# A change to a kernel

A Trainium2 kernel in Tile for eight cores. Each change is traced through the code before it is run; then its result is given, and at the end why.

## The inputs

From the reference program:

~~~python
kernel_name = 'mk_hybrid_d1_jaxref_r8_71bbf6'
~~~

The reference program's inputs, by name, type and shape, before any split over the cores:

~~~text
L0_attn_a_in_features: bfloat16 [8, 512, 128]
L0_attn_a_w_q: bfloat16 [1024, 128]
L0_attn_a_w_k: bfloat16 [1024, 128]
L0_attn_a_w_v: bfloat16 [1024, 128]
L0_attn_a_w_o: bfloat16 [128, 1024]
L0_attn_b_Wq: bfloat16 [16, 128, 64]
L0_attn_b_Wk: bfloat16 [16, 128, 64]
L0_attn_b_Wv: bfloat16 [16, 128, 64]
L0_attn_b_Wo: bfloat16 [1024, 128]
L0_attn_b_gamma: bfloat16 [128]
L0_attn_b_beta: bfloat16 [128]
L0_ffn_Win: bfloat16 [128, 64]
L0_ffn_bin_: bfloat16 [64]
L0_ffn_W1: bfloat16 [64, 16]
L0_ffn_b1: bfloat16 [64, 16]
L0_ffn_W2: bfloat16 [64, 16]
L0_ffn_b2: bfloat16 [64]
L0_ffn_Wout: bfloat16 [64, 128]
L0_ffn_bout: bfloat16 [128]
~~~

## The kernel

This version passes the check below.

~~~python
import heapq
from concourse import bass, mybir
F32 = mybir.dt.float32
BF16 = mybir.dt.bfloat16
ACT = mybir.ActivationFunctionType
ALU = mybir.AluOpType
ENG = mybir.EngineType
AX = mybir.AxisListType.X
def input_shard_spec():
    cores = ("core_a", "core_b", "hbm")
    return {
        "L0_attn_a_in_features": (cores, None, None),
        "L0_attn_b_Wq": (cores, None, None),
        "L0_attn_b_Wk": (cores, None, None),
    }
PE_COL = 0.53
WINDOW = 250
POOL_RSTD = ("l3_2", "l3_3", "y0", "y1", "l4_0", "l4_1")
TUNE = {}
LAT = {"PE": 190, "DVE": 130, "ACT": 150, "POOL": 170, "DMA": 0}
def c_pe(cols, n=1):
    return {"PE": max(cols * PE_COL, 27.0 * n)}
def dve_ps(n):
    return 66 + n / 0.96
def act_ps(n):
    return 51 + 0.833 * n
class Op:
    __slots__ = ("cost", "fn", "reads", "writes", "take", "give", "bias", "deps", "succ", "prio", "eng", "end", "idx", "start", "after", "name", "ready0", "rdy", "rank")
    def __init__(self, name, cost, fn, reads, writes, take, give, bias, ready0):
        self.name, self.cost, self.fn, self.reads, self.writes = name, cost, fn, reads, writes
        self.take, self.give, self.bias, self.ready0 = take, give, bias, ready0
        self.deps, self.succ, self.after = set(), [], set()
class Plan:
    def __init__(self):
        self.ops = []
    def op(self, name, cost, fn, r=(), w=(), take=None, give=None, bias=0.0, ready=0.0):
        o = Op(name, cost, fn, tuple(r), tuple(w), take, give, bias, ready)
        self.ops.append(o)
        return o
    def schedule(self, slots, caps):
        last_w, readers = {}, {}
        for i, o in enumerate(self.ops):
            o.idx = i
            for k in o.reads:
                if k in last_w:
                    o.deps.add(last_w[k])
                readers.setdefault(k, []).append(o)
            for k in o.writes:
                if k in last_w:
                    o.deps.add(last_w[k])
                for q in readers.pop(k, ()):
                    if q is not o:
                        o.deps.add(q)
                last_w[k] = o
            o.deps.discard(o)
            for d in o.deps:
                d.succ.append(o)
        for o in reversed(self.ops):
            c = min(o.cost.values())
            o.prio = c + max([s.prio + 160 for s in o.succ], default=0.0)
            o.rank = o.bias + TUNE.get(o.idx, 0) - o.prio
            o.rdy = None
        free = {kind: [(0.0, s) for s in ids] for kind, ids in slots.items()}
        last_give = {}
        held, place = {}, {}
        count = {}
        tfree = {"PE": 0.0, "DVE": 0.0, "ACT": 0.0, "POOL": 0.0, "DMA": 0.0}
        pend = {o.idx: len(o.deps) for o in self.ops}
        avail = [o for o in self.ops if not o.deps]
        order = []
        left = len(self.ops)
        while left:
            cand = []
            for o in avail:
                base = o.ready0
                slot = None
                if o.take:
                    tag, kind = o.take
                    grp = tag.split(".", 1)[0]
                    cap = caps.get(grp)
                    if not free[kind] or (cap and count.get(grp, 0) >= cap):
                        continue
                    slot = min(free[kind])
                    base = max(base, slot[0])
                if o.rdy is None:
                    o.rdy = [(e, c, max([d.end + (0 if d.eng == e and e in ("PE", "POOL") else LAT[d.eng]) for d in o.deps], default=0.0)) for e, c in o.cost.items()]
                end, t, e, c = min([(max(base, r, tfree[e]) + c, max(base, r, tfree[e]), e, c) for e, c, r in o.rdy])
                cand.append((t, o.rank, o, e, c, slot))
            assert cand, "stuck"
            t0 = min(cand, key=lambda q: (q[0], q[1]))
            t, _, o, e, c, slot = min((q for q in cand if q[3] == t0[3] and q[0] <= t0[0] + max(min(WINDOW, 0.5 * t0[4]), 0.35 * t0[4])), key=lambda q: (q[1], q[0]))
            o.start, o.end, o.eng = t, t + c, e
            tfree[e] = t + c
            if o.take:
                tag, kind = o.take
                free[kind].remove(slot)
                held[tag] = (kind, slot[1])
                place[tag] = slot[1]
                if slot[1] in last_give:
                    o.after.add(last_give[slot[1]])
                g = tag.split(".")[0]
                count[g] = count.get(g, 0) + 1
            if o.give:
                kind, s = held.pop(o.give)
                free[kind].append((o.end + 60, s))
                last_give[s] = o
                count[o.give.split(".")[0]] -= 1
            order.append((t, o, e))
            avail.remove(o)
            left -= 1
            for s in o.succ:
                pend[s.idx] -= 1
                if not pend[s.idx]:
                    avail.append(s)
        return order, place, max(o.end for o in self.ops)
    def emission(self, order):
        queues = {e: [] for e in ("DMA", "ACT", "DVE", "POOL", "PE")}
        n = 0
        for _, o, e in order:
            queues[e].append(o)
            n += 1
        done, pos, out = set(), {e: 0 for e in queues}, []
        while len(out) < n:
            for e, q in queues.items():
                if pos[e] < len(q) and all(d.idx in done for d in q[pos[e]].deps | q[pos[e]].after):
                    o = q[pos[e]]
                    pos[e] += 1
                    done.add(o.idx)
                    out.append(o)
                    break
            else:
                raise AssertionError("no order")
        return out
class Slots:
    def __init__(self):
        self.tiles, self.place = {}, {}
    def __call__(self, tag):
        return self.tiles[self.place[tag]]
def kernel(tc, ins, outs):
    nc = tc.nc
    x_in = ins["L0_attn_a_in_features"]
    out = outs[0]
    plan, ps = Plan(), Slots()
    op = plan.op
    V, A, G, T = nc.vector, nc.scalar, nc.gpsimd, nc.tensor
    with (
        tc.sbuf_pool(name="const", bufs=1) as cp,
        tc.psum_pool(name="ps", bufs=1) as pp,
    ):
        def sb(name, shape, dt=BF16):
            return cp.tile(shape, dt, name=name)
        for i in range(8):
            ps.tiles["M%d" % i] = pp.tile([128, 512], F32, name="psM%d" % i)
        ff = lambda n: ins["L0_ffn_" + n]
        x0 = sb("x0", [128, 4, 128])
        wqa, wka, wva = (sb(n, [128, 8, 128]) for n in ("wqa", "wka", "wva"))
        woa = sb("woa", [128, 1024])
        wqb, wkb = sb("wqb", [128, 2, 64]), sb("wkb", [128, 2, 64])
        win1, w1bc = sb("win1", [128, 64]), sb("w1bc", [128, 1024])
        wout, wout2 = sb("wout", [64, 128]), sb("wout2", [128, 128])
        w2, win0 = sb("w2", [128, 8]), sb("win0", [128, 64])
        w1n, b1n, wbn = (sb(n, [64, 16]) for n in ("w1n", "b1n", "wbn"))
        binc_, binc, b2, bout = sb("binc_", [64, 1]), sb("binc", [64, 1], F32), sb("b2", [64, 1]), sb("bout", [1, 128])
        wvb, wob = sb("wvb", [128, 16, 64]), sb("wob", [128, 8, 128])
        gam, bet = sb("gam", [128, 128]), sb("bet", [128, 128])
        sy, sc = nc.sync.dma_start, nc.scalar.dma_start
        wv3 = lambda n: ins["L0_attn_a_w_" + n][:, :].rearrange("(p c) i -> p c i", p=128)
        hde = lambda n: ins["L0_attn_b_W" + n][:, :, :].rearrange("h d e -> d h e")
        sy(out=x0[:], in_=x_in[0].rearrange("(t p) d -> p t d", p=128))
        sc(out=wqb[:], in_=hde("q"))
        sy(out=wkb[:], in_=hde("k"))
        sc(out=wqa[:], in_=wv3("q"))
        sy(out=wka[:], in_=wv3("k"))
        sc(out=woa[:], in_=ins["L0_attn_a_w_o"][:, :])
        nc.scalar.preload_act_table_set("natural_log_exp_and_others")
        sy(out=w1n[:], in_=ff("W1")[:, :])
        sy(out=b1n[:], in_=ff("b1")[:, :])
        sy(out=binc_[:], in_=ff("bin_")[:].unsqueeze(1))
        sy(out=win1[:], in_=ff("Win")[:, :])
        sy(out=win0[:], in_=ff("Win")[0, :].partition_broadcast(128))
        sy(out=wva[:], in_=wv3("v"))
        sy(out=w1bc[1:128], in_=ff("W1")[:, :].rearrange("m h -> (m h)").partition_broadcast(127))
        ident = sb("ident", [128, 128])
        dummy = sb("dummy", [128, 512])
        epst = sb("epst", [128, 2], F32)
        vb = sb("vb", [128, 4, 132])
        va = sb("va", [128, 4, 16, 65])
        one1, one_col = sb("one1", [1, 128]), sb("one_col", [128, 1])
        V.memset(one_col[:], 1.0)
        V.memset(ident[:], 1.0)
        V.memset(dummy[:], 0.0)
        G.affine_select(ident[:], ident[:], pattern=[[1, 128]], compare_op=ALU.is_equal, fill=0.0, base=0, channel_multiplier=-1)
        tri = sb("tri", [128, 128])
        V.memset(tri[:], 1.0)
        G.affine_select(tri[:], tri[:], pattern=[[1, 128]], compare_op=ALU.is_ge, fill=0.0, base=0, channel_multiplier=-1)
        dup = sb("dup", [64, 64, 2])
        V.tensor_copy(dup[:], ident[0:64, 0:64].unsqueeze(2).to_broadcast([64, 64, 2]))
        mhalf = sb("mhalf", [128, 2], F32)
        G.memset(mhalf[:], -0.5)
        V.memset(epst[:, 0:1], 1e-5)
        V.memset(epst[:, 1:2], 1e-3)
        V.memset(vb[:, :, 128:129], 1.0)
        V.memset(va[:, :, :, 64:65], 1.0)
        V.memset(one1[:], 1.0)
        G.tensor_copy(binc[:], binc_[:])
        G.tensor_scalar(wbn[:], w1n[:], binc[:], None, ALU.mult)
        G.tensor_tensor(wbn[:], wbn[:], b1n[:], ALU.add)
        sy(out=w1bc[0:1, :], in_=wbn[:])
        sy(out=wout[:], in_=ff("Wout")[:, :])
        sy(out=w2[:], in_=ff("W2")[:, :].rearrange("m (k c) -> (m k) c", k=2))
        sy(out=b2[:], in_=ff("b2")[:].unsqueeze(1))
        sy(out=bout[:], in_=ff("bout")[:].unsqueeze(0))
        sy(out=wvb[:], in_=hde("v"))
        sy(out=bet[:], in_=ins["L0_attn_b_beta"][:].partition_broadcast(128))
        sy(out=wob[:], in_=ins["L0_attn_b_Wo"][:, :].rearrange("(c p) d -> p c d", p=128))
        sy(out=gam[:], in_=ins["L0_attn_b_gamma"][:].partition_broadcast(128))
        xnT1, tq = sb("xnT1", [128, 512]), sb("tq", [128, 512])
        x1, x2, x3 = (sb(n, [128, 4, 128], F32) for n in ("x1", "x2", "x3"))
        x4 = sb("x4", [128, 514])
        X4 = [0, 128, 256, 386]
        lsum = sb("lsum", [128, 68], F32)
        xn3 = sb("xn3", [128, 4, 128])
        xnT2, xnT3, xnT4 = (sb(n, [128, 512]) for n in ("xnT2", "xnT3", "xnT4"))
        x2b = sb("x2b", [128, 4, 128], F32)
        ah = sb("ah", [128, 16, 128])
        amat, bmat = sb("amat", [128, 128]), sb("bmat", [128, 128])
        woT = sb("woT", [128, 8, 128])
        w2o, winc = sb("w2o", [128, 8, 128]), sb("winc", [128, 8, 64, 2])
        cb = sb("cb", [128, 128], F32)
        wind = sb("wind", [128, 64])
        w2s, g0 = sb("w2s", [128, 8], F32), sb("g0", [64, 128])
        def cols(t):
            return slice(t * 128, t * 128 + 128)
        def bf(tag, n):
            return ps(tag)[:, 0 : (n + 1) // 2].bitcast(BF16)
        def evac(name, tag, dst, src, n, r, w, bias=0.0, give=True, eng=("DVE", "ACT"), half=False):
            cost = {}
            if "DVE" in eng:
                cost["DVE"] = dve_ps(n / 2 if half else n)
            if "ACT" in eng:
                cost["ACT"] = act_ps(n)
            op(name, cost, lambda e: (V.tensor_copy if e == "DVE" else A.copy)(dst(), src()), r, w, give=tag if give else None, bias=bias)
        def ln(name, x, xk, ts, which=0, bias=0.0, bf_src=False, xn=None, xnT=None, one=False, pool=False):
            n = len(ts)
            st, mv = sb("st_" + name, [128, n, 6], F32), sb("mv_" + name, [128, n, 2], F32)
            lg, rs = sb("lg_" + name, [128, n], F32), sb("rs_" + name, [128, n], F32)
            k = lambda s: s + "_" + name
            for j, t in enumerate(ts):
                op(k("stats"), {"DVE": 202}, lambda e, j=j, t=t: V.bn_stats(st[:, j, :], x[:, t, :]), [xk(t)], [k("st%d" % j)], bias=bias, ready=2850 if bf_src else 0)
                op(k("aggr"), {"DVE": 75}, lambda e, j=j: V.bn_aggr(mv[:, j, :], st[:, j, :]), [k("st%d" % j)], [k("mv%d" % j)], bias=bias)
            mk, eps = [k("mv%d" % j) for j in range(n)], (1e-5, 1e-3)[which]
            if pool:
                def f(e):
                    G.tensor_scalar(lg[:], mv[:, :, 1], eps, None, ALU.add)
                    G.tensor_tensor(rs[:], lg[:], mhalf[:, 0:n], ALU.pow)
                op(k("rs"), {"POOL": 445 + 160 * n}, f, mk, [k("rs")], bias=bias)
            else:
                op(k("ln"), {"ACT": 188}, lambda e: A.activation(lg[:], mv[:, :, 1], ACT.Ln, bias=epst[:, which : which + 1]), mk, [k("lg")], bias=bias)
                op(k("rs"), {"ACT": 95}, lambda e: A.activation(rs[:], lg[:], ACT.Exp, scale=-0.5), [k("lg")], [k("rs")], bias=bias)
            if xnT is None:
                return mv, rs
            first = 0
            if xn is None:
                xn, first = sb("xn_" + name, [128, n, 128]), ts[0]
            f0 = 0
            if one:
                f0 = 1
                for t in ts:
                    G.memset(xn[:, t - first, 0:1], 1.0)
            tag = "mm." + k("pt")
            for j, t in enumerate(ts):
                op(k("xn"), {"DVE": 225} if bf_src else {"DVE": 257, "POOL": 760}, lambda e, j=j, t=t: (G if e == "POOL" else V).tensor_scalar(xn[:, t - first, f0:], x[:, t, f0:], mv[:, j, 0:1], rs[:, j : j + 1], ALU.subtract, ALU.mult),
                   [xk(t), k("mv%d" % j), k("rs")], [k("xn%d" % t)], bias=bias)
            for j, t in enumerate(ts):
                op(k("tr"), c_pe(128), lambda e, j=j, t=t: T.transpose(bf(tag, n * 128)[:, cols(j)], xn[:, t - first, :], ident[:]), [k("xn%d" % t)] + [k("pt0")] * (j > 0), [k("pt%d" % j)], take=(tag, "M") if j == 0 else None, bias=bias)
            evac(k("xnT"), tag, lambda: xnT[:, ts[0] * 128 : (ts[-1] + 1) * 128], lambda: bf(tag, n * 128), n * 128, [k("pt%d" % j) for j in range(n)], [k("xnT%d" % t) for t in ts], bias=bias, half=True)
        SAFE = 76.0
        ones_f = sb("ones_f", [128, 128], F32)
        G.memset(ones_f[:], 1.0)
        def gate(name, a, ak, scale, gt, value, bias):
            C, D, acc = sb("C_" + name, [128, 128]), sb("D_" + name, [128, 128]), sb("acc_" + name, [128, 1], F32)
            k = lambda q: q + "_g" + name
            tags = ["mm." + k(q) for q in ("pc", "pd", "pe")]
            op(k("pc"), c_pe(128), lambda e: T.matmul(ps(tags[0])[:, :128], lhsT=a, rhs=a, start=True, stop=True), [ak], [k("pc")], take=(tags[0], "M"), bias=bias)
            evac(k("C"), tags[0], lambda: C[:], lambda: ps(tags[0])[:, :128], 128, [k("pc")], [k("C")], bias=bias)
            op(k("pd"), c_pe(128), lambda e: T.matmul(ps(tags[1])[:, :128], lhsT=C[:], rhs=C[:], start=True, stop=True), [k("C")], [k("pd")], take=(tags[1], "M"), bias=bias)
            op(k("acc"), {"ACT": 250}, lambda e: A.activation(D[:], ps(tags[1])[:, :128], ACT.Square, accum_out=acc[:]), [k("pd")], [k("acc")], give=tags[1], bias=bias)
            op(k("pe"), {"PE": 130}, lambda e: T.matmul(ps(tags[2])[:, 0:1], lhsT=ones_f[:], rhs=acc[:], start=True, stop=True), [k("acc")], [k("pe")], take=(tags[2], "M"), bias=bias)
            op(k("gate"), {"DVE": 70}, lambda e: V.tensor_scalar(gt, ps(tags[2])[:, 0:1], (SAFE / (128.0 * scale)) ** 8, value, ALU.is_le, ALU.mult), [k("pe")], [k("gate")], give=tags[2], bias=bias)
            return k("gate")
        gates = sb("gates", [128, 3], F32)
        def fold_a():
            def f(e):
                for c in range(8):
                    T.matmul(ps("mm.pa")[:, :128], lhsT=wqa[:, c, :], rhs=wka[:, c, :], start=c == 0, stop=c == 7)
            op("pa", c_pe(1024), f, [], ["pa"], take=("mm.pa", "M"), ready=4900)
            evac("amat", "mm.pa", lambda: amat[:], lambda: ps("mm.pa")[:, :128], 128, ["pa"], ["amat"])
            gate("a", amat[:], "amat", 1.0 / 32.0, gates[:, 0:1], 1.0 / 32.0, 0.0)
        def fold_v():
            wov = woa[:].rearrange("o (p c) -> o p c", c=8)
            def f(e):
                for c in range(8):
                    T.transpose(bf("mm.pw", 1024)[:, cols(c)], wov[:, :, c], ident[:])
            op("pw", c_pe(1024), f, [], ["pw"], take=("mm.pw", "M"), ready=6100)
            evac("woT", "mm.pw", lambda: woT[:].rearrange("p c j -> p (c j)"), lambda: bf("mm.pw", 1024), 1024, ["pw"], ["woT"], half=True)
            def f2(e):
                for c in range(8):
                    T.matmul(ps("mm.pb")[:, :128], lhsT=wva[:, c, :], rhs=woT[:, c, :], start=c == 0, stop=c == 7)
            op("pb", c_pe(1024), f2, ["woT"], ["pb"], take=("mm.pb", "M"), ready=6500)
            evac("bmat", "mm.pb", lambda: bmat[:], lambda: ps("mm.pb")[:, :128], 128, ["pb"], ["bmat"])
        ahm, ahg = sb("ahm", [128, 2, 128]), sb("ahg", [128, 2, 128])
        def fold_b(bias):
            for src, nme in ((wqb, "wqT"), (wkb, "wkT")):
                dst = sb(nme, [128, 128])
                tag = "mm." + nme
                op("tr_" + nme, c_pe(128), lambda e, tag=tag, src=src: T.transpose(bf(tag, 128), src[:].rearrange("p h e -> p (h e)"), ident[:]), [], ["p" + nme], take=(tag, "M"), bias=bias, ready=3400)
                evac(nme, tag, lambda dst=dst: dst[:], lambda tag=tag: bf(tag, 128), 128, ["p" + nme], [nme], bias=bias, half=True)
                if nme == "wqT":
                    wqT = dst
                else:
                    wkT = dst
            for h in range(2):
                r = slice(64 * h, 64 * h + 64)
                tag = "mm.pah%d" % h
                op("pah", c_pe(128), lambda e, r=r, tag=tag: T.matmul(ps(tag)[:, :128], lhsT=wqT[r, :], rhs=wkT[r, :], start=True, stop=True), ["wqT", "wkT"], ["pah%d" % h], take=(tag, "M"), bias=bias)
                evac("ahm", tag, lambda h=h: ahm[:, h, :], lambda tag=tag: ps(tag)[:, :128], 128, ["pah%d" % h], ["ahm%d" % h], bias=bias)
                gk = gate("b%d" % h, ahm[:, h, :], "ahm%d" % h, 0.125, gates[:, 1 + h : 2 + h], 1.0, bias)
                op("ahg", {"DVE": 170, "ACT": 300}, lambda e, h=h: V.tensor_scalar(ahg[:, h, :], ahm[:, h, :], gates[:, 1 + h : 2 + h], None, ALU.mult) if e == "DVE" else A.mul(ahg[:, h, :], ahm[:, h, :], gates[:, 1 + h : 2 + h]), ["ahm%d" % h, gk], ["ahg%d" % h], bias=bias)
            def f(e):
                with tc.collective(replica_groups=[list(range(8))], shared_outs=[ah[:]], sems=1) as cc:
                    (recv,) = cc.sems
                    cc.remote_dma_broadcast_einops(ah[:].rearrange("p (r h) j -> p r (h j)", r=8), ahg[:].rearrange("p h j -> p (h j)"), remote_sem=recv, repeat="R p f -> S p R f")
                    cc.wait_inc(recv, 16, acquire=[ah[:]])
            op("send_ah", {"POOL": 500}, f, ["ahg0", "ahg1"], ["ahs"], bias=bias)
            op("recv_ah", {"DMA": 2300}, lambda e: None, ["ahs"], ["ah"], bias=bias)
        def ffn_weights(bias):
            rd = 9000
            op("wind", {"DVE": 100}, lambda e: V.tensor_tensor(wind[:], win1[:], win0[:], ALU.subtract), [], ["wind"], bias=bias, ready=6500)
            op("wind0", {"DVE": 80}, lambda e: V.memset(wind[0:1, :], 1.0), ["wind"], ["wind"], bias=bias)
            for i in range(2):
                ms = slice(32 * i, 32 * i + 32)
                op("winc", {"DVE": 600, "POOL": 1230}, lambda e, i=i, ms=ms: (V if e == "DVE" else G).tensor_tensor(winc[:, :, ms, :], wind[:, ms].unsqueeze(1).unsqueeze(3).to_broadcast([128, 8, 32, 2]), w1bc[:, 512 * i : 512 * i + 512].rearrange("p (m k c) -> p c m k", k=2, c=8), ALU.mult), ["wind"], ["winc%d" % i], bias=bias, ready=9700)
            op("w2s", {"DVE": 70}, lambda e: V.tensor_copy(w2s[:], w2[:]), [], ["w2s"], bias=bias, ready=10200)
            op("pwo", c_pe(128), lambda e: T.matmul(ps("mm.pwo")[:, :128], lhsT=dup[:].rearrange("p m k -> p (m k)"), rhs=wout[:], start=True, stop=True), [], ["pwo"], take=("mm.pwo", "M"), bias=bias, ready=9700)
            evac("wout2", "mm.pwo", lambda: wout2[:], lambda: ps("mm.pwo")[:, :128], 128, ["pwo"], ["wout2"], bias=bias)
            op("w2o", {"POOL": 1850}, lambda e: (V if e == "DVE" else G).tensor_tensor(w2o[:], wout2[:].unsqueeze(1).to_broadcast([128, 8, 128]), w2s[:].unsqueeze(2).to_broadcast([128, 8, 128]), ALU.mult), ["w2s", "wout2"], ["w2o"], bias=bias)
            op("g0", {"DVE": 135}, lambda e: V.tensor_scalar(g0[:], b2[:].to_broadcast([64, 128]), 1.0, None, ALU.mult), [], ["g0"], bias=bias, ready=10400)
            def f(e):
                T.matmul(ps("mm.pcb")[:, :128], lhsT=g0[:], rhs=wout[:], start=True, stop=False)
                T.matmul(ps("mm.pcb")[:, :128], lhsT=one1[:], rhs=bout[:], start=False, stop=True)
            op("pcb", c_pe(256), f, ["g0"], ["pcb"], take=("mm.pcb", "M"), bias=bias)
            evac("cb", "mm.pcb", lambda: cb[:], lambda: ps("mm.pcb")[:, :128], 128, ["pcb"], ["cb"], bias=bias)
        xcs = [sb("xc%d" % t, [128, 128], F32) for t in range(4)]
        hs = [sb("h%d" % t, [128, 8, 128]) for t in range(4)]
        def ffn(name, x, xk, xnT, xnk, t, dst, dk, bias=0.0):
            k = lambda s: s + "_" + name
            xc, h = xcs[t], hs[t]
            op(k("xc"), {"POOL": 409}, lambda e: G.tensor_tensor(xc[:], x[:, t, :], cb[:], ALU.add), [xk, "cb"], [k("xc")], bias=bias + 600)
            tu = ["mm." + k("u%d" % i) for i in range(2)]
            def fu(e, i):
                for c in range(4 * i, 4 * i + 4):
                    T.matmul(ps(tu[i])[:, cols(c - 4 * i)], lhsT=winc[:, c].rearrange("p m k -> p (m k)"), rhs=xnT[:, cols(t)], start=True, stop=True)
            def f2(e):
                for c in range(8):
                    T.matmul(ps("mm." + k("pf"))[:, :128], lhsT=h[:, c, :], rhs=w2o[:, c, :], start=c == 0, stop=c == 7)
            hv = lambda c0, c1: h[:, c0:c1, :].rearrange("p c q -> p (c q)")
            op(k("u0"), c_pe(512), lambda e: fu(e, 0), [xnk, "winc0", "winc1"], [k("u0")], take=(tu[0], "M"), bias=bias)
            op(k("u1"), c_pe(512), lambda e: fu(e, 1), [xnk, "winc0", "winc1"], [k("u1")], take=(tu[1], "M"), bias=bias)
            def relu(i):
                def f(e):
                    if e == "DVE":
                        V.tensor_scalar(hv(4 * i, 4 * i + 4), ps(tu[i])[:], 0.0, None, ALU.max)
                    else:
                        A.activation(hv(4 * i, 4 * i + 4), ps(tu[i])[:], ACT.Relu)
                op(k("h%d" % i), {"DVE": 598, "ACT": 478}, f, [k("u%d" % i)], [k("h%d" % i)], give=tu[i], bias=bias)
            relu(0)
            relu(1)
            op(k("pf"), c_pe(1024), f2, [k("h0"), k("h1"), "w2o"], [k("pf")], take=("mm." + k("pf"), "M"), bias=bias)
            op(k("dst"), {"DVE": 200}, lambda e: V.tensor_tensor(dst, ps("mm." + k("pf"))[:, :128], xc[:], ALU.add), [k("pf"), k("xc")], [dk], give="mm." + k("pf"), bias=bias)
        def proj_a(ts):
            n = len(ts)
            cs = slice(ts[0] * 128, (ts[-1] + 1) * 128)
            xk = ["xnT%d_l1_%d" % (t, ts[0]) for t in ts]
            q, v = "mm.ptq%d" % ts[0], "mm.pvb%d" % ts[0]
            op("ptq", c_pe(n * 128), lambda e: T.matmul(ps(q)[:, : n * 128], lhsT=amat[:], rhs=xnT1[:, cs], start=True, stop=True), xk + ["amat"], [q], take=(q, "M"))
            evac("tq", q, lambda: tq[:, cs], lambda: ps(q)[:, : n * 128], n * 128, [q], ["tq%d" % t for t in ts])
            def f(e):
                for j, t in enumerate(ts):
                    T.matmul(ps(v)[:, cols(j)], lhsT=xnT1[:, cols(t)], rhs=bmat[:], start=True, stop=True)
            op("pvb", c_pe(n * 128), f, xk + ["bmat"], [v], take=(v, "M"))
            evac("vb", v, lambda: vb[:, ts[0] : ts[0] + n, 0:128], lambda: ps(v)[:, : n * 128].rearrange("p (t j) -> p t j", j=128), n * 128, [v], ["vb%d" % t for t in ts])
        def attn_a(t, bias):
            w = (t + 1) * 128
            ts_, tp = "S.a%d" % t, "pv.a%d" % t
            pe = sb("pea_%d" % t, [128, 4, 128])
            l1 = ["xnT%d_l1_%d" % (kt, 2 * (kt // 2)) for kt in range(t + 1)]
            def f(e):
                for kt in range(t + 1):
                    T.matmul(ps(ts_)[:, cols(kt)], lhsT=xnT1[:, cols(kt)], rhs=tq[:, cols(t)], start=True, stop=True)
            def f2(e):
                for kt in range(t + 1):
                    T.matmul(ps(tp)[:, 0:129], lhsT=pe[:, kt, :], rhs=vb[:, kt, 0:129], start=kt == 0, stop=kt == t)
            k = lambda s: "%sa%d" % (s, t)
            op(k("s"), c_pe(w), f, l1 + ["tq%d" % t], [k("s")], take=(ts_, "M"), bias=bias)
            op(k("exp"), {"ACT": act_ps(w) + 93}, lambda e: A.activation(pe[:, 0 : t + 1, :].rearrange("p a q -> p (a q)"), ps(ts_)[:, :w], ACT.Exp, scale=gates[:, 0:1]), [k("s"), "gate_ga"], [k("pe")], give=ts_, bias=bias)
            op(k("mask"), {"POOL": 238, "DVE": 140}, lambda e: G.affine_select(pe[:, t, :], pe[:, t, :], pattern=[[1, 128]], compare_op=ALU.is_ge, fill=0.0, base=0, channel_multiplier=-1) if e == "POOL" else V.tensor_tensor(pe[:, t, :], pe[:, t, :], tri[:], ALU.mult), [k("pe")], [k("pe")], bias=bias)
            op(k("pv"), c_pe((t + 1) * 129), f2, [k("pe")] + ["vb%d" % kt for kt in range(t + 1)], [k("pv")], take=(tp, "M"), bias=bias)
            op(k("rcp"), {"DVE": 71}, lambda e: V.reciprocal(lsum[:, 64 + t : 65 + t], ps(tp)[:, 128:129]), [k("pv")], [k("rcp")], bias=bias)
            op(k("x1"), {"DVE": 263}, lambda e: V.scalar_tensor_tensor(x1[:, t, :], ps(tp)[:, 0:128], lsum[:, 64 + t : 65 + t], x0[:, t, :], ALU.mult, ALU.add), [k("rcp")], ["x1_%d" % t], give=tp, bias=bias)
        thb = [sb("th%d" % t, [128, 16, 128]) for t in range(4)]
        pexps = [sb("pexp%d" % t, [128, 4 * (t + 1), 512]) for t in range(4)]
        ctxs = [sb("ctx%d" % t, [128, 16, 64]) for t in range(4)]
        def proj_b(t, bias):
            xk = "xnT%d_l3_%d" % (t, t)
            op("x2b%d" % t, {"POOL": 381}, lambda e: G.tensor_tensor(x2b[:, t, :], x2[:, t, :], bet[:], ALU.add), ["x2_%d" % t], ["x2b%d" % t], bias=bias + 6000)
            th = thb[t]
            for q4 in range(4):
                tag = "mm.th%d_%d" % (t, q4)
                def f(e, q4=q4, tag=tag):
                    for c in range(4):
                        T.matmul(ps(tag)[:, cols(c)], lhsT=ah[:, q4 * 4 + c, :], rhs=xnT3[:, cols(t)], start=True, stop=True)
                op("pth", c_pe(512), f, [xk, "ah"], [tag], take=(tag, "M"), bias=bias)
                evac("th", tag, lambda q4=q4: th[:, q4 * 4 : q4 * 4 + 4, :].rearrange("p h q -> p (h q)"), lambda tag=tag: ps(tag)[:], 512, [tag], ["th%d_%d" % (t, q4)], bias=bias)
            for hf in range(2):
                tag = "mm.va%d_%d" % (t, hf)
                op("pva", c_pe(512), lambda e, hf=hf, tag=tag: T.matmul(ps(tag)[:], lhsT=xnT3[:, cols(t)], rhs=wvb[:, hf * 8 : hf * 8 + 8, :].rearrange("p h e -> p (h e)"), start=True, stop=True), [xk], [tag], take=(tag, "M"), bias=bias)
                evac("va", tag, lambda hf=hf: va[:, t, hf * 8 : hf * 8 + 8, 0:64], lambda tag=tag: ps(tag)[:].rearrange("p (h e) -> p h e", e=64), 512, [tag], ["va%d_%d" % (t, hf)], bias=bias)
        PVG = [(0, 6), (6, 12), (12, 16)]
        def attn_b(t, bias):
            th = thb[t]
            blocks = [(q4, kt) for q4 in range(4) for kt in range(t, -1, -1)]
            pexp = pexps[t]
            loc = {}
            for i, (q4, kt) in enumerate(blocks):
                tag, pk = "S.b%d_%d" % (t, i), "p%d_%d_%d" % (t, q4, kt)
                loc[(q4, kt)] = i
                op("s" + tag, c_pe(512), lambda e, q4=q4, kt=kt, tag=tag: T.matmul(ps(tag)[:], lhsT=xnT3[:, cols(kt)], rhs=th[:, q4 * 4 : q4 * 4 + 4, :].rearrange("p h q -> p (h q)"), start=True, stop=True),
                   ["th%d_%d" % (t, q4), "xnT%d_l3_%d" % (kt, kt)], [tag], take=(tag, "M"), bias=bias)
                op("e" + tag, {"ACT": 478}, lambda e, i=i, tag=tag: A.activation(pexp[:, i, :], ps(tag)[:], ACT.Exp, scale=0.125), [tag], [pk], give=tag, bias=bias)
                if kt == t:
                    def m(e, i=i):
                        dg = pexp[:, i, :].rearrange("p (h q) -> p h q", q=128)
                        if e == "DVE":
                            V.tensor_tensor(dg, dg, tri[:].unsqueeze(1).to_broadcast([128, 4, 128]), ALU.mult)
                            return
                        G.affine_select(dg, dg, pattern=[[0, 4], [1, 128]], compare_op=ALU.is_ge, fill=0.0, base=0, channel_multiplier=-1)
                    op("m" + tag, {"POOL": 579, "DVE": 340}, m, [pk], [pk], bias=bias)
            ctx, ctxT = ctxs[t], sb("ctxT%d" % t, [128, 8, 128])
            tpy = "py.%d" % t
            k = lambda s, i="": "%s%d_b%s" % (s, t, i)
            for gi, (h0, h1) in enumerate(PVG):
                n = h1 - h0
                tag = "pv.b%d_%d" % (t, gi)
                def f(e, h0=h0, h1=h1, tag=tag):
                    for h in range(h0, h1):
                        for kt in range(t + 1):
                            T.matmul(ps(tag)[:, (h - h0) * 65 : (h - h0) * 65 + 65], lhsT=pexp[:, loc[(h // 4, kt)], (h % 4) * 128 : (h % 4) * 128 + 128], rhs=va[:, kt, h, :], start=kt == 0, stop=kt == t)
                q4s = sorted({h // 4 for h in range(h0, h1)})
                hfs = sorted({h // 8 for h in range(h0, h1)})
                op("pv" + tag, c_pe(n * (t + 1) * 65, n * (t + 1)), f, ["p%d_%d_%d" % (t, q4, kt) for q4 in q4s for kt in range(t + 1)] + ["va%d_%d" % (kt, hf) for hf in hfs for kt in range(t + 1)], [k("pv", gi)], take=(tag, "M"), bias=bias)
                pv3 = lambda n=n, tag=tag: ps(tag)[:, 0 : n * 65].rearrange("p (h e) -> p h e", e=65)
                rl = lsum[:, t * 16 + h0 : t * 16 + h1]
                op("rc" + tag, {"DVE": 96}, lambda e, rl=rl, pv3=pv3: V.reciprocal(rl, pv3()[:, :, 64]), [k("pv", gi)], [k("rl", gi)], bias=bias)
                op("cx" + tag, {"DVE": dve_ps(n * 64)}, lambda e, rl=rl, pv3=pv3, h0=h0, h1=h1, n=n: V.tensor_tensor(ctx[:, h0:h1, :], pv3()[:, :, 0:64], rl.unsqueeze(2).to_broadcast([128, n, 64]), ALU.mult), [k("rl", gi)], [k("cx", gi)], give=tag, bias=bias)
                c0, c1 = h0 // 2, h1 // 2
                tt = "mm.ct%d_%d" % (t, gi)
                def f3(e, c0=c0, c1=c1, tt=tt):
                    for c in range(c0, c1):
                        T.transpose(bf(tt, 512)[:, cols(c - c0)], ctx[:, 2 * c : 2 * c + 2, :].rearrange("p h e -> p (h e)"), ident[:])
                op("tr" + tt, c_pe((c1 - c0) * 128), f3, [k("cx", gi)], [tt], take=(tt, "M"), bias=bias)
                evac("ctxT", tt, lambda c0=c0, c1=c1: ctxT[:, c0:c1, :].rearrange("p c q -> p (c q)"), lambda c0=c0, c1=c1, tt=tt: bf(tt, 512)[:, : (c1 - c0) * 128], (c1 - c0) * 128, [tt], [k("ctxT", gi)], bias=bias, half=True)
                def f4(e, c0=c0, c1=c1):
                    for c in range(c0, c1):
                        T.matmul(ps("mm." + tpy)[:, :128], lhsT=ctxT[:, c, :], rhs=wob[:, c, :], start=c == 0, stop=c == 7)
                op("py%d" % t, c_pe((c1 - c0) * 128), f4, [k("ctxT", gi)], [tpy], take=("mm." + tpy, "M") if gi == 0 else None, bias=bias)
            y = sb("y%d" % t, [128, 1, 128], F32)
            op("y%d" % t, {"DVE": 202}, lambda e: V.tensor_tensor(y[:, 0, :], ps("mm." + tpy)[:, :128], xn3[:, t, :], ALU.add), [tpy, "xn%d_l3_%d" % (t, t)], [k("y")], give="mm." + tpy, bias=bias)
            nm = "y%d" % t
            mv, rs = ln(nm, y, lambda _: k("y"), [0], which=1, bias=bias, pool=nm in POOL_RSTD)
            yg = sb("yg%d" % t, [128, 128], F32)
            op("yg%d" % t, {"DVE": 263}, lambda e: V.scalar_tensor_tensor(yg[:], y[:, 0, :], mv[:, 0, 0:1], gam[:], ALU.subtract, ALU.mult), [k("y"), "mv0_" + nm], [k("yg")], bias=bias)
            op("x3%d" % t, {"DVE": 263}, lambda e: V.scalar_tensor_tensor(x3[:, t, :], yg[:], rs[:, 0:1], x2b[:, t, :], ALU.mult, ALU.add), [k("yg"), "rs_" + nm, "x2b%d" % t], ["x3_%d" % t], bias=bias)
        every = {}
        def send(t0, w, ev=None):
            if ev is None:
                ev = sb("every%d" % t0, [128, 8, w])[:]
            with tc.collective(replica_groups=[list(range(8))], shared_outs=[ev], sems=1) as cc:
                (recv,) = cc.sems
                cc.remote_dma_broadcast_einops(ev, x4[:, X4[t0] : X4[t0] + w], remote_sem=recv, repeat="R p f -> S p R f")
                cc.wait_inc(recv, 16, acquire=[ev])
            return ev
        def store(ev, t, c0):
            sy(out=out[:, t * 128 : t * 128 + 128, :].rearrange("b p d -> p b d"), in_=ev[:, :, c0 : c0 + 128])
        def gather(t0, n, extra=(), bias=0.0):
            def f(e):
                every[t0] = send(t0, n * 128 + 2 * len(extra))
                for j in range(n):
                    store(every[t0], t0 + j, 128 * j)
            op("gather%d" % t0, {"POOL": 500}, f, ["x4_%d" % t for t in range(t0, t0 + n)] + list(extra), ["every%d" % t0], bias=bias)
        ok1, ok2 = sb("ok1", [128, 68], F32), sb("ok2", [128, 68], F32)
        ok3, okc, gmin = sb("ok3", [128, 1]), sb("okc", [128, 1], F32), sb("gmin", [128, 1], F32)
        flag = sb("flag", [1, 1], mybir.dt.int32)
        def check_sums():
            keys = ["rcpa%d" % t for t in range(4)] + ["rl%d_b%d" % (t, gi) for t in range(4) for gi in range(3)]
            op("ok1", {"DVE": 140}, lambda e: V.tensor_scalar(ok1[:], lsum[:], 1e-30, None, ALU.is_ge), keys, ["ok1"], bias=8000)
            op("ok2", {"DVE": 140}, lambda e: V.scalar_tensor_tensor(ok2[:], lsum[:], 1e24, ok1[:], ALU.is_le, ALU.mult), ["ok1"], ["ok2"], bias=8000)
            op("ok3", {"DVE": 140}, lambda e: V.tensor_reduce(okc[:], ok2[:], axis=AX, op=ALU.min), ["ok2"], ["ok3"], bias=8000)
            op("ok3g", {"DVE": 70}, lambda e: V.tensor_reduce(gmin[:], gates[:], axis=AX, op=ALU.min), ["gate_ga", "gate_gb0", "gate_gb1"], ["gmin"], bias=8000)
            op("ok3h", {"DVE": 70}, lambda e: V.scalar_tensor_tensor(okc[:], gmin[:], 0.0, okc[:], ALU.is_gt, ALU.mult), ["ok3", "gmin"], ["ok3"], bias=8000)
            op("ok4", {"DVE": 70}, lambda e: V.tensor_copy(x4[:, 384:386], okc[:].to_broadcast([128, 2])), ["ok3"], ["ok"], bias=8000)
        def read_flag():
            V.tensor_reduce(ok3[:], every[2][:, :, 128], axis=AX, op=ALU.min)
            T.matmul(ps.tiles["M0"][0:1, 0:1], lhsT=ok3[:], rhs=one_col[:], start=True, stop=True)
            V.tensor_scalar(flag[:], ps.tiles["M0"][0:1, 0:1], 127.5, None, ALU.is_lt)
            return nc.values_load(flag[0:1, 0:1], min_val=0, max_val=1, skip_runtime_bounds_check_because="the result of a comparison is 0 or 1")
        def exact():
            with tc.collective(replica_groups=[list(range(8))], shared_outs=[ah[:]], sems=1) as cc:
                (recv,) = cc.sems
                cc.remote_dma_broadcast_einops(ah[:].rearrange("p (r h) j -> p r (h j)", r=8), ahm[:].rearrange("p h j -> p (h j)"), remote_sem=recv, repeat="R p f -> S p R f")
                cc.wait_inc(recv, 16, acquire=[ah[:]])
            M = [ps.tiles["M%d" % i] for i in range(8)]
            fb = lambda name, shape, dt=BF16: sb("fb_" + name, shape, dt)
            mask, sm = fb("mask", [128, 896], F32), fb("sm", [128, 512], F32)
            big = pexps[3][:].rearrange("p a q -> p (a q)")
            P, PT, again = big[:, 0:512], big[:, 512:1024].rearrange("p (a q) -> p a q", q=128), big[:, 1024 : 1024 + 8 * 514].rearrange("p (r w) -> p r w", r=8)
            mx, rl = fb("mx", [128, 1], F32), fb("rl", [128, 1], F32)
            st, mv, lg, rs = fb("st", [128, 6], F32), fb("mv", [128, 2], F32), fb("lg", [128, 1], F32), fb("rs", [128, 1], F32)
            xn, xn1, xT, h, xc = fb("xn", [128, 128]), fb("xn1", [128, 128]), fb("xT", [128, 128]), hs[0], fb("xc", [128, 128], F32)
            y1, y2, y3, y4, yb = (fb(n, [128, 128], F32) for n in ("y1", "y2", "y3", "y4", "yb"))
            th, ctx, ctxT, yo = thb[0], ctxs[0], ctxs[1][:].rearrange("p h e -> p (h e)").rearrange("p (c q) -> p c q", q=128), fb("yo", [128, 4, 128])
            V.memset(xnT3[:], 0.0)
            V.memset(va[:, :, :, 0:64], 0.0)
            V.memset(xn1[:, 0:1], 1.0)
            G.memset(mask[:], 0.0)
            G.affine_select(mask[:], mask[:], pattern=[[-1, 896]], compare_op=ALU.is_ge, fill=-3e38, base=384, channel_multiplier=1)
            def norm(x, which):
                V.bn_stats(st[:], x)
                V.bn_aggr(mv[:], st[:])
                A.activation(lg[:], mv[:, 1:2], ACT.Ln, bias=epst[:, which : which + 1])
                A.activation(rs[:], lg[:], ACT.Exp, scale=-0.5)
            def norm_T(x, dst, out_T, f0=0):
                norm(x, 0)
                V.tensor_scalar(dst[:, f0:], x[:, f0:], mv[:, 0:1], rs[:], ALU.subtract, ALU.mult)
                T.transpose(M[7][:, 0:64].bitcast(BF16), dst[:], ident[:])
                V.tensor_copy(out_T, M[7][:, 0:64].bitcast(BF16))
            def softmax(scale, t, v):
                V.scalar_tensor_tensor(sm[:], M[0][:], scale, mask[:, bass.ds(t * -128 + 384, 512)], ALU.mult, ALU.add)
                V.tensor_reduce(mx[:], sm[:], axis=AX, op=ALU.max)
                V.tensor_scalar(mx[:], mx[:], -1.0, None, ALU.mult)
                A.activation(P, sm[:], ACT.Exp, bias=mx[:])
                for kt in range(4):
                    T.transpose(M[1][:, 0:256].bitcast(BF16)[:, cols(kt)], P[:, cols(kt)], ident[:])
                V.tensor_copy(big[:, 512:1024], M[1][:, 0:256].bitcast(BF16))
                w = v(0).free_size()
                for kt in range(4):
                    T.matmul(M[2][:, 0:w], lhsT=PT[:, kt, :], rhs=v(kt), start=kt == 0, stop=kt == 3)
                V.reciprocal(rl[:], M[2][:, w - 1 : w])
            def ff2(x, dst):
                norm_T(x, xn1, xT[:], 1)
                for c in range(8):
                    T.matmul(M[3 + c // 4][:, cols(c % 4)], lhsT=winc[:, c].rearrange("p m k -> p (m k)"), rhs=xT[:], start=True, stop=True)
                for i in range(2):
                    A.activation(h[:, 4 * i : 4 * i + 4, :].rearrange("p c q -> p (c q)"), M[3 + i][:], ACT.Relu)
                for c in range(8):
                    T.matmul(M[5][:, :128], lhsT=h[:, c, :], rhs=w2o[:, c, :], start=c == 0, stop=c == 7)
                V.tensor_tensor(xc[:], x, cb[:], ALU.add)
                V.tensor_tensor(dst, M[5][:, :128], xc[:], ALU.add)
            with tc.For_i(0, 4) as t:
                tcol = bass.ds(t * 128, 128)
                one = lambda ap: ap.rearrange("p o d -> p (o d)")
                T.matmul(M[0][:], lhsT=tq[:, tcol], rhs=xnT1[:], start=True, stop=True)
                softmax(1.0 / 32.0, t, lambda kt: vb[:, kt, 0:129])
                V.scalar_tensor_tensor(y1[:], M[2][:, 0:128], rl[:], one(x0[:, bass.ds(t, 1), :]), ALU.mult, ALU.add)
                ff2(y1[:], y2[:])
                norm_T(y2[:], xn, xT[:])
                V.tensor_copy(xnT3[:, tcol], xT[:])
                V.tensor_tensor(yb[:], y2[:], bet[:], ALU.add)
                for q4 in range(4):
                    for c in range(4):
                        T.matmul(M[3 + q4 % 2][:, cols(c)], lhsT=ah[:, 4 * q4 + c, :], rhs=xT[:], start=True, stop=True)
                    A.copy(th[:, 4 * q4 : 4 * q4 + 4, :].rearrange("p h q -> p (h q)"), M[3 + q4 % 2][:])
                for hf in range(2):
                    T.matmul(M[5 + hf][:], lhsT=xT[:], rhs=wvb[:, 8 * hf : 8 * hf + 8, :].rearrange("p h e -> p (h e)"), start=True, stop=True)
                    V.tensor_copy(va[:, bass.ds(t, 1), 8 * hf : 8 * hf + 8, 0:64].rearrange("p o h e -> p (o h) e"), M[5 + hf][:].rearrange("p (h e) -> p h e", e=64))
                with tc.For_i(0, 16) as hd:
                    T.matmul(M[0][:], lhsT=one(th[:, bass.ds(hd, 1), :]), rhs=xnT3[:], start=True, stop=True)
                    softmax(0.125, t, lambda kt: one(va[:, kt, bass.ds(hd, 1), :]))
                    V.tensor_scalar(one(ctx[:, bass.ds(hd, 1), :]), M[2][:, 0:64], rl[:], None, ALU.mult)
                for c in range(8):
                    T.transpose(M[6][:].bitcast(BF16)[:, cols(c)], ctx[:, 2 * c : 2 * c + 2, :].rearrange("p h e -> p (h e)"), ident[:])
                V.tensor_copy(ctxs[1][:].rearrange("p h e -> p (h e)"), M[6][:].bitcast(BF16))
                for c in range(8):
                    T.matmul(M[5][:, :128], lhsT=ctxT[:, c, :], rhs=wob[:, c, :], start=c == 0, stop=c == 7)
                V.tensor_tensor(y3[:], M[5][:, :128], xn[:], ALU.add)
                norm(y3[:], 1)
                V.scalar_tensor_tensor(y4[:], y3[:], mv[:, 0:1], gam[:], ALU.subtract, ALU.mult)
                V.scalar_tensor_tensor(y4[:], y4[:], rs[:], yb[:], ALU.mult, ALU.add)
                ff2(y4[:], one(yo[:, bass.ds(t, 1), :]))
            for t in range(4):
                V.tensor_copy(x4[:, X4[t] : X4[t] + 128], yo[:, t, :])
            send(0, 514, again)
            for t in range(4):
                store(again, t, X4[t])
        def warm(n, ready, w=512, r=()):
            for i in range(n):
                tag = "warm.%d_%d" % (ready, i)
                op("warm", {"PE": w / 1.2 if ready < 4000 else w / 1.95}, lambda e, tag=tag: T.matmul(ps(tag)[:, :w], lhsT=dummy[:, :128], rhs=dummy[:, :w], start=True, stop=True), r, [tag], take=(tag, "M"), give=tag, bias=1e9, ready=0 if r else ready)
        warm(7, 880)
        for i in range(12):
            warm(1, 5500 + 900 * i)
        TB = 3000.0
        ln("l1_0", x0, lambda t: "x0", [0, 1], bf_src=True, xnT=xnT1)
        ln("l1_2", x0, lambda t: "x0", [2, 3], bf_src=True, xnT=xnT1, bias=6000)
        fold_a()
        fold_v()
        proj_a([0, 1])
        proj_a([2, 3])
        ffn_weights(0.0)
        fold_b(0.0)
        for t in range(4):
            bz = t * TB
            attn_a(t, bz)
            ln("l2_%d" % t, x1, lambda t: "x1_%d" % t, [t], bias=bz, xnT=xnT2, one=True, pool="l2_%d" % t in POOL_RSTD)
            ffn("f1_%d" % t, x1, "x1_%d" % t, xnT2, "xnT%d_l2_%d" % (t, t), t, x2[:, t, :], "x2_%d" % t, bias=bz)
            ln("l3_%d" % t, x2, lambda t: "x2_%d" % t, [t], bias=bz, xn=xn3, xnT=xnT3, pool="l3_%d" % t in POOL_RSTD)
            proj_b(t, bz)
            attn_b(t, bz)
            ln("l4_%d" % t, x3, lambda t: "x3_%d" % t, [t], bias=bz, xnT=xnT4, one=True, pool="l4_%d" % t in POOL_RSTD)
            ffn("f2_%d" % t, x3, "x3_%d" % t, xnT4, "xnT%d_l4_%d" % (t, t), t, x4[:, X4[t] : X4[t] + 128], "x4_%d" % t, bias=bz)
        for i, key in enumerate(["y3_b", "mv0_y3", "rs_y3", "x3_3", "mv0_l4_3", "rs_l4_3", "xnT3_l4_3", "h0_f2_3"]):
            warm(1 if i == 6 else 2, 50000 + i, r=[key])
        gather(0, 2)
        check_sums()
        gather(2, 1, ["ok"])
        gather(3, 1)
        order, place, span = plan.schedule({"M": ["M%d" % i for i in range(8)]}, {"S": 4, "pv": 2, "warm": 1})
        ps.place = place
        with tc.manual_schedule(engines={ENG.PE, ENG.DVE, ENG.Activation, ENG.Pool}):
            for o in plan.emission(order):
                o.fn(o.eng)
        bad = read_flag()
        with tc.If(bad > 0):
            exact()
~~~

## The check

Each version is built for the chip and then run in the instruction-level simulator with its race detector on. The run must end, and the outputs must be finite and agree with the reference within bounds. A version can fail by a data race, a semaphore race, a deadlock, NaN or inf, wrong values, a read of memory that it has not written, or a refusal by the build. The simulator fills memory that was never written with NaN and refuses most reads of bytes that still belong to an earlier tile. Tile gives a tile its slot at its first write; tiles of one tag take their slots in the order in which the code first writes them, while other ready work may be reordered; a deadlock over slots is found when the kernel is built.

## Change 1, to the kernel above

~~~diff
--- before.py
+++ after.py
@@ -15,7 +15,9 @@
     }
 PE_COL = 0.53
 WINDOW = 250
+POOL_H = 574
 POOL_RSTD = ("l3_2", "l3_3", "y0", "y1", "l4_0", "l4_1")
+POOL_CHUNKS = {"f1_2": 4, "f1_3": 8, "f2_0": 8, "f2_1": 8, "f2_2": 4}
 TUNE = {}
 LAT = {"PE": 190, "DVE": 130, "ACT": 150, "POOL": 170, "DMA": 0}
 def c_pe(cols, n=1):
@@ -159,6 +161,9 @@
         win1, w1bc = sb("win1", [128, 64]), sb("w1bc", [128, 1024])
         wout, wout2 = sb("wout", [64, 128]), sb("wout2", [128, 128])
         w2, win0 = sb("w2", [128, 8]), sb("win0", [128, 64])
+        w1p, b1p, binrow = sb("w1p", [128, 8]), sb("b1p", [128, 8]), sb("binrow", [1, 64])
+        wins, w1s, nb1, wb = sb("wins", [128, 64, 2]), sb("w1s", [128, 8], F32), sb("nb1", [128, 8], F32), sb("wb", [128, 8], F32)
+        gs, gK, cbs = sb("gs", [128, 2], F32), sb("gK", [128, 2, 128]), sb("cbs", [128, 2, 128], F32)
         w1n, b1n, wbn = (sb(n, [64, 16]) for n in ("w1n", "b1n", "wbn"))
         binc_, binc, b2, bout = sb("binc_", [64, 1]), sb("binc", [64, 1], F32), sb("b2", [64, 1]), sb("bout", [1, 128])
         wvb, wob = sb("wvb", [128, 16, 64]), sb("wob", [128, 8, 128])
@@ -207,6 +212,9 @@
         G.tensor_tensor(wbn[:], wbn[:], b1n[:], ALU.add)
         sy(out=w1bc[0:1, :], in_=wbn[:])
         sy(out=wout[:], in_=ff("Wout")[:, :])
+        for tl, nm in ((w1p, "W1"), (b1p, "b1")):
+            sy(out=tl[:], in_=ff(nm)[:, :].rearrange("m (k c) -> (m k) c", k=2))
+        sy(out=binrow[:], in_=ff("bin_")[:].unsqueeze(0))
         sy(out=w2[:], in_=ff("W2")[:, :].rearrange("m (k c) -> (m k) c", k=2))
         sy(out=b2[:], in_=ff("b2")[:].unsqueeze(1))
         sy(out=bout[:], in_=ff("bout")[:].unsqueeze(0))
@@ -253,7 +261,7 @@
                 def f(e):
                     G.tensor_scalar(lg[:], mv[:, :, 1], eps, None, ALU.add)
                     G.tensor_tensor(rs[:], lg[:], mhalf[:, 0:n], ALU.pow)
-                op(k("rs"), {"POOL": 445 + 160 * n}, f, mk, [k("rs")], bias=bias)
+                op(k("rs"), {"POOL": 620 + 160 * n}, f, mk, [k("rs")], bias=bias)
             else:
                 op(k("ln"), {"ACT": 188}, lambda e: A.activation(lg[:], mv[:, :, 1], ACT.Ln, bias=epst[:, which : which + 1]), mk, [k("lg")], bias=bias)
                 op(k("rs"), {"ACT": 95}, lambda e: A.activation(rs[:], lg[:], ACT.Exp, scale=-0.5), [k("lg")], [k("rs")], bias=bias)
@@ -350,12 +358,35 @@
                 T.matmul(ps("mm.pcb")[:, :128], lhsT=one1[:], rhs=bout[:], start=False, stop=True)
             op("pcb", c_pe(256), f, ["g0"], ["pcb"], take=("mm.pcb", "M"), bias=bias)
             evac("cb", "mm.pcb", lambda: cb[:], lambda: ps("mm.pcb")[:, :128], 128, ["pcb"], ["cb"], bias=bias)
+            def f(e):
+                G.tensor_copy(wins[:], wind[:].unsqueeze(2).to_broadcast([128, 64, 2]))
+                G.tensor_copy(wins[0:1], binrow[:].unsqueeze(2).to_broadcast([1, 64, 2]))
+                G.tensor_copy(w1s[:], w1p[:])
+                G.tensor_scalar(nb1[:], b1p[:], -1.0, None, ALU.mult)
+                G.tensor_tensor(wb[:], w2[:], b1p[:], ALU.mult)
+            op("wins", {"POOL": 900}, f, ["wind"], ["wins"], bias=bias + 2000, ready=10300)
+            def f(e):
+                V.tensor_reduce(gs[:, 0:1], wb[:, 4:8], axis=AX, op=ALU.add)
+                V.tensor_reduce(gs[:, 1:2], wb[:], axis=AX, op=ALU.add)
+                V.tensor_copy(gK[:], gs[:].unsqueeze(2).to_broadcast([128, 2, 128]))
+            op("gK", {"DVE": 500}, f, ["wins"], ["gK"], bias=bias + 6000)
+            def f(e):
+                for i in range(2):
+                    o = ps("mm.pcb2")[:, cols(i)]
+                    T.matmul(o, lhsT=gK[:, i, :], rhs=wout2[:], start=True, stop=False)
+                    T.matmul(o, lhsT=g0[:], rhs=wout[:], start=False, stop=False)
+                    T.matmul(o, lhsT=one1[:], rhs=bout[:], start=False, stop=True)
+            op("pcb2", c_pe(768), f, ["g0", "gK", "wout2"], ["pcb2"], take=("mm.pcb2", "M"), bias=bias + 6000)
+            evac("cbs", "mm.pcb2", lambda: cbs[:].rearrange("p i d -> p (i d)"), lambda: ps("mm.pcb2")[:, :256], 256, ["pcb2"], ["cbs"], bias=bias + 6000)
         xcs = [sb("xc%d" % t, [128, 128], F32) for t in range(4)]
+        ss = [sb("s%d" % t, [128, 128]) for t in range(4)]
         hs = [sb("h%d" % t, [128, 8, 128]) for t in range(4)]
         def ffn(name, x, xk, xnT, xnk, t, dst, dk, bias=0.0):
             k = lambda s: s + "_" + name
             xc, h = xcs[t], hs[t]
-            op(k("xc"), {"POOL": 409}, lambda e: G.tensor_tensor(xc[:], x[:, t, :], cb[:], ALU.add), [xk, "cb"], [k("xc")], bias=bias + 600)
+            np_ = POOL_CHUNKS.get(name, 0)
+            cc = cbs[:, np_ // 4 - 1, :] if np_ else cb[:]
+            op(k("xc"), {"POOL": 409, "DVE": 200}, lambda e: (G if e == "POOL" else V).tensor_tensor(xc[:], x[:, t, :], cc, ALU.add), [xk, "cbs" if np_ else "cb"], [k("xc")], bias=bias + 600)
             tu = ["mm." + k("u%d" % i) for i in range(2)]
             def fu(e, i):
                 for c in range(4 * i, 4 * i + 4):
@@ -364,8 +395,6 @@
                 for c in range(8):
                     T.matmul(ps("mm." + k("pf"))[:, :128], lhsT=h[:, c, :], rhs=w2o[:, c, :], start=c == 0, stop=c == 7)
             hv = lambda c0, c1: h[:, c0:c1, :].rearrange("p c q -> p (c q)")
-            op(k("u0"), c_pe(512), lambda e: fu(e, 0), [xnk, "winc0", "winc1"], [k("u0")], take=(tu[0], "M"), bias=bias)
-            op(k("u1"), c_pe(512), lambda e: fu(e, 1), [xnk, "winc0", "winc1"], [k("u1")], take=(tu[1], "M"), bias=bias)
             def relu(i):
                 def f(e):
                     if e == "DVE":
@@ -373,9 +402,18 @@
                     else:
                         A.activation(hv(4 * i, 4 * i + 4), ps(tu[i])[:], ACT.Relu)
                 op(k("h%d" % i), {"DVE": 598, "ACT": 478}, f, [k("u%d" % i)], [k("h%d" % i)], give=tu[i], bias=bias)
-            relu(0)
-            relu(1)
-            op(k("pf"), c_pe(1024), f2, [k("h0"), k("h1"), "w2o"], [k("pf")], take=("mm." + k("pf"), "M"), bias=bias)
+            for i in range(2 - np_ // 4):
+                op(k("u%d" % i), c_pe(512), lambda e, i=i: fu(e, i), [xnk, "winc0", "winc1"], [k("u%d" % i)], take=(tu[i], "M"), bias=bias)
+                relu(i)
+            hk = [k("h%d" % i) for i in range(2 - np_ // 4)]
+            if np_:
+                sv, tg = ss[t], "mm." + k("s")
+                op(k("s"), c_pe(128), lambda e: T.matmul(ps(tg)[:, :128], lhsT=wins[:].rearrange("p m k -> p (m k)"), rhs=xnT[:, cols(t)], start=True, stop=True), [xnk, "wins"], [k("s")], take=(tg, "M"), bias=bias)
+                evac(k("sv"), tg, lambda: sv[:], lambda: ps(tg)[:, :128], 128, [k("s")], [k("sv")], bias=bias)
+                for c in range(8 - np_, 8):
+                    op(k("hp%d" % c), {"POOL": POOL_H}, lambda e, c=c: (G if e == "POOL" else V).tensor_scalar(h[:, c, :], sv[:], w1s[:, c : c + 1], nb1[:, c : c + 1], ALU.mult, ALU.max), [k("sv"), "wins"], [k("hp%d" % c)], bias=bias)
+                    hk.append(k("hp%d" % c))
+            op(k("pf"), c_pe(1024), f2, hk + ["w2o"], [k("pf")], take=("mm." + k("pf"), "M"), bias=bias)
             op(k("dst"), {"DVE": 200}, lambda e: V.tensor_tensor(dst, ps("mm." + k("pf"))[:, :128], xc[:], ALU.add), [k("pf"), k("xc")], [dk], give="mm." + k("pf"), bias=bias)
         def proj_a(ts):
             n = len(ts)
~~~

### Trace

Step 1. Hunks in order.
- `POOL_H`, `POOL_CHUNKS` are new constants: f1_2 and f2_2 get 4, f1_3, f2_0 and f2_1 get 8.
- New SBUF tiles: `w1p`, `b1p`, `binrow`, `wins`, `w1s`, `nb1`, `wb`, `gs`, `gK`, `cbs`.
- Three new loads on the sync queue fill `w1p`, `b1p`, `binrow`.
- The `rs` Pool cost becomes `620 + 160 * n`; this alters the plan only.
- `ffn_weights` gains ops `wins` (Pool), `gK` (DVE), `pcb2` (PE, tag `mm.pcb2`) and its evacuation into `cbs`.
- `ss` is four bf16 tiles [128,128].
- `ffn`: `xc` may run on DVE and picks `cb` or a row of `cbs`. The u/relu pairs run `2 - np_ // 4` times. A new matmul with tag `mm.s_*`, an evacuation into `ss[t]` and `np_` Pool ops `hp%d` follow; `pf` reads `hk + ["w2o"]`.

Step 2. Is the algebra equal? Before, row 0 of `wind` is 1, row 0 of `w1bc` is W1*bin + b1, and row 0 of xnT is 1 through `G.memset(xn[:, t - first, 0:1], 1.0)`. So u = W1*(x·wind + bin) + b1. Now `G.tensor_copy(wins[0:1], binrow...)` puts bin in row 0, so s = x·wind + bin. Then `ALU.mult, ALU.max` gives max(w1*s, -b1), which equals relu(w1*s + b1) - b1. The missing part is the sum of w2*b1*Wout, a constant per output column. `wb = w2*b1p`, summed over c, then `lhsT=gK[:, i, :], rhs=wout2[:]` sums over p = (m k). The missing constant is restored exactly in form.

Step 3. Do the layouts match? `w1p` and `b1p` use `"m (k c) -> (m k) c", k=2`, the same view as `w2`: partition 2m+k, column c, source column 8k+c. `winc` takes `(m k c) -> p c m k` flattened to (m k), so chunk c of h has partition 2m+k also. `wins` repeats each m twice, giving the same partitions. All three agree, with [64,16] sources already loaded that way into `w1n`, `b1n`, `w2`.

Step 4. Is the right row of `cbs` chosen? For np_=4 the Pool chunks are `range(8 - np_, 8)` = 4..7; index `4 // 4 - 1` = 0; `gs[:, 0:1]` sums `wb[:, 4:8]`. For np_=8 chunks are 0..7, index 1, `gs[:, 1:2]` sums all of `wb`. For np_=0, `cb` is used. Each has its own constant.

Step 5. Are all eight chunks of h written before `pf`? f1_0: np_=0, loop i=0,1, hk = h0,h1. f1_2: i=0 writes chunks 0..3, hp4..hp7 write the rest. f2_1: no u ops, hp0..hp7. f2_3: like f1_0, so the warm-up key `"h0_f2_3"` still has a writer. `fu(e, i)` and `c=c` bind by default; `sv`, `tg` and `cc` are locals of one `ffn` call. `pf` waits on every producer through `hk`.

Step 6. Is every new operand ordered after its writer? The plan may move ops, so keys matter. `wins` reads "wind", whose last writer is `wind0`, and that op itself depends on the first. `gK` reads "wins", the key of the op that writes `wb`. `pcb2` reads g0, gK, wout2; `wout`, `one1`, `bout` are filled before the plan is emitted, as are `w1p`, `b1p`, `binrow`, `w2`. `hp` reads the sv key and "wins", which covers `w1s` and `nb1`. `xc` reads "cbs" where that row is used. No read precedes its write in the emitted order.

Step 7. Can reuse of `hs[t]`, `ss[t]` or `xcs[t]` by f2 overtake f1, given that no key is shared? hp_f2 needs sv_f2, then xnT4, x3_t, `x2b`, x2_t, which is the f1 `dst`, after f1 `pf`, which read h after the f1 hp ops read `ss[t]`. xc_f2 reads x3_t, after the f1 `dst` that read xc. The data chain covers the three tiles.

Step 8. PSUM banks. `pcb2` writes columns 0..127, then 128..255 of one bank. The second `start=True` clears the written-bits of the whole bank, as the Trainium skill's page on PSUM states, but group 0 is then complete and its data stay. The three matmuls of a group have K of 128, 64 and 1, all from partition 0, so their row groups overlap; the skill's tensor page has matmuls start and complete in program order. The evacuation of 256 columns has `give`. `mm.s_*` has one 128-column matmul and one evacuation that gives the bank back. A later taker waits through `after` on that give.

Step 9. Can the slot planner be stuck? `pf` takes a bank only when all hp ops are placed, so slow Pool work does not hold one. `dst` waits for `xc`, which for Pool tiles waits on `cbs` and so on one bank for `pcb2`. For all eight to be held then would need several waiting `pf` banks besides S at most 4 and pv at most 2, both released without taking another `pf`. Held u banks leave by relu, with no take. The exact plan cannot be counted by hand, but no cycle of holds appears. `emission` follows a list that is already topological.

Step 10. Operand rules. The Pool cannot touch PSUM, by the skill's GPSIMD page: `hp` reads `sv`, `w1s`, `nb1`, all SBUF, and writes SBUF. `wins` copies and products are SBUF. The scalars are F32 [128,1] columns, both the same dtype. `tensor_reduce` writes F32 `gs`. `xc` on DVE has two inputs, both from partition 0. New loads are bf16 to bf16 tiles from the same sources as `w1n`, `b1n`, `binc_`, so no cast on the sync queue.

Step 11. Does one Pool op read what another Q7 core wrote in the previous op? `wins[0:1]` rewrites partition 0, core 0, after the same core wrote it. `wb` is read by DVE. Each core stays in its own 16 partitions, so the barrier warning in the GPSIMD page has no purchase here.

Step 12. Precision. s is rounded to bf16 and w1*s again; -b1 is exact because `b1p` is bf16 and `nb1` F32. `gK` is rounded to bf16 once. These are the size of the roundings in `winc` and `w2o`, unless b1 is large against the result; the draw is not printed. The residual `xc` stays F32.

Step 13. The exact branch uses `winc`, `w2o`, `cb` and `hs[0]`, all still written. Added SBUF is about 4 KiB a partition, with the large tiles near 40 + 16 + 8 + 8 KiB; space is no concern. Collectives keep one order on every core, as each builds the same plan.

Step 14. Weighing. No certain fault was found. The leftover doubts are the tolerance to the max(w1*s, -b1) form and an uncounted slot plan. The riskiest new access is `pf` reading Pool-written chunks of h, closed by `hk.append(k("hp%d" % c))`. The forecast is that the version passes.

Verdict before the run: it passes the check (chance of passing: 84 in 100).

### Result

The version passed the check.

## Why change 1 passed

A near version read memory that it had not written, or went out of bounds:

~~~text
concourse.bass_interp.WorkerFailure: Worker process crashed during simulation: 1 (exit code 1), 2 (exit code 1), 3 (exit code 1), 4 (exit code 1), 7 (exit code 1), 8 (exit code 1)
Worker 1 raised RuntimeError: Attempt to read data for sbuf tensor g0_215 (id: 71) accessed memory that's uninitialized
(The other workers' errors are in this exception's `raised`, and on stderr.)
~~~

From that version to this one (the hunks that bear on the fault; one other is left out):

~~~diff
--- before.py
+++ after.py
@@ -353,4 +353,10 @@
             evac("wout2", "mm.pwo", lambda: wout2[:], lambda: ps("mm.pwo")[:, :128], 128, ["pwo"], ["wout2"], bias=bias)
             op("w2o", {"POOL": 1850}, lambda e: (V if e == "DVE" else G).tensor_tensor(w2o[:], wout2[:].unsqueeze(1).to_broadcast([128, 8, 128]), w2s[:].unsqueeze(2).to_broadcast([128, 8, 128]), ALU.mult), ["w2s", "wout2"], ["w2o"], bias=bias)
+            op("g0", {"DVE": 135}, lambda e: V.tensor_scalar(g0[:], b2[:].to_broadcast([64, 128]), 1.0, None, ALU.mult), [], ["g0"], bias=bias, ready=10400)
+            def f(e):
+                T.matmul(ps("mm.pcb")[:, :128], lhsT=g0[:], rhs=wout[:], start=True, stop=False)
+                T.matmul(ps("mm.pcb")[:, :128], lhsT=one1[:], rhs=bout[:], start=False, stop=True)
+            op("pcb", c_pe(256), f, ["g0"], ["pcb"], take=("mm.pcb", "M"), bias=bias)
+            evac("cb", "mm.pcb", lambda: cb[:], lambda: ps("mm.pcb")[:, :128], 128, ["pcb"], ["cb"], bias=bias)
             def f(e):
                 G.tensor_copy(wins[:], wind[:].unsqueeze(2).to_broadcast([128, 64, 2]))
@@ -373,10 +379,4 @@
             op("pcb2", c_pe(768), f, ["g0", "gK", "wout2"], ["pcb2"], take=("mm.pcb2", "M"), bias=bias + 6000)
             evac("cbs", "mm.pcb2", lambda: cbs[:].rearrange("p i d -> p (i d)"), lambda: ps("mm.pcb2")[:, :256], 256, ["pcb2"], ["cbs"], bias=bias + 6000)
-            op("g0", {"DVE": 135}, lambda e: V.tensor_scalar(g0[:], b2[:].to_broadcast([64, 128]), 1.0, None, ALU.mult), [], ["g0"], bias=bias, ready=10400)
-            def f(e):
-                T.matmul(ps("mm.pcb")[:, :128], lhsT=g0[:], rhs=wout[:], start=True, stop=False)
-                T.matmul(ps("mm.pcb")[:, :128], lhsT=one1[:], rhs=bout[:], start=False, stop=True)
-            op("pcb", c_pe(256), f, ["g0"], ["pcb"], take=("mm.pcb", "M"), bias=bias)
-            evac("cb", "mm.pcb", lambda: cb[:], lambda: ps("mm.pcb")[:, :128], 128, ["pcb"], ["cb"], bias=bias)
         xcs = [sb("xc%d" % t, [128, 128], F32) for t in range(4)]
         ss = [sb("s%d" % t, [128, 128]) for t in range(4)]
~~~

The version holds. The easiest place to break was the new `pcb2`, which reads `g0`. In `schedule` a reader gets a dependency only from an op already listed (`if k in last_w`). A write listed later instead takes the earlier reader as its own dependency, through `readers.pop(k, ())`. Listing order thus decides the direction of the edge. Here `op("g0", ...)` stands before `op("pcb2", ..., ["g0", "gK", "wout2"], ...)`, so `pcb2` follows the DVE write.

In the near version the `g0` op stands after `pcb2`. `pcb2` then has no edge from `g0`, and `g0` must wait for `pcb2`; `emission` therefore places the read first on every schedule. The message fits: `sbuf tensor g0_215 ... accessed memory that's uninitialized`. The message does not name the reading instruction; it is very likely the `T.matmul(o, lhsT=g0[:], ...)` in `pcb2`, since `pcb` still follows `g0` there. The deciding rule comes from the kernel's own planner code; the message confirms it.

The other new readers are listed after their writers too: `wins` after `wind0`, `gK` after `wins`, and the `hp%d` ops after `k("sv")`.

On a chip. No chip run of this version is shown, and a pass in the simulator leaves that open.

The trace in hindsight. The forecast was right. Step 6 decided it, but only in part: it lists "g0, gK, wout2" without testing that the `g0` op is listed before `pcb2`, which is what makes the edge.

Step 3 is false in "already loaded that way into `w1n`, `b1n`, `w2`": only `w2` is loaded through the `"m (k c) -> (m k) c"` view, while `w1n` and `b1n` are loaded plain as [64,16]. Its layout result stands without that.

Step 13 is false in "Added SBUF is about 4 KiB a partition". Unpadded, the new tiles add 3,080 bytes, of which `cbs` takes 1,024, the four `ss` tiles 1,024 together and `gK` 512.

Step 9 is false in "would need several waiting `pf` banks besides S at most 4 and pv at most 2": `mm.py.*` also holds a bank while later groups still take pv and `mm.ct` banks. Its "no cycle of holds" was a guess; the build settles it, since `assert cand, "stuck"` did not fire.

Step 12 guessed at input values that are not printed; the pass settles that tolerance in the simulator.

To carry over. When an op is added or moved in a planner that derives edges from listing order, check that each key it reads is written by an op listed earlier, unless its data are filled before the plan is emitted; a writer listed later is forced after the reader.
